# A change to a kernel

A Trainium2 kernel in raw Bass. Each change is traced through the code before it is run; then its result is given, and at the end why.

## The inputs

From the reference program:

~~~python
kernel_name = 'mk_adaln_d2_jaxref_r8_9cff30'
~~~

The reference program's inputs, by name, type and shape:

~~~text
L0_attn_x: float32 [2, 1024, 128]
L0_attn_norm_w: float32 [2, 128]
L0_attn_Win: float32 [2, 512, 128]
L0_attn_conv_w: float32 [2, 256, 4]
L0_attn_conv_b: float32 [2, 256]
L0_attn_Wx: float32 [2, 96, 256]
L0_attn_Wdt: float32 [2, 256, 64]
L0_attn_bdt: float32 [2, 256]
L0_attn_A_log: float32 [2, 256, 16]
L0_attn_Dp: float32 [2, 256]
L0_attn_Wout: float32 [2, 128, 256]
L0_ffn_Wq: float32 [128, 1024]
L0_ffn_bq: float32 [1024]
L0_ffn_Wk: float32 [128, 1024]
L0_ffn_bk: float32 [1024]
L0_ffn_Wv: float32 [128, 1024]
L0_ffn_bv: float32 [1024]
L0_ffn_Wr: float32 [128, 16]
L0_ffn_br: float32 [16]
L0_ffn_Wo: float32 [256, 128]
L0_ffn_bo: float32 [128]
L0_c: float32 [2, 128]
L0_wmod: float32 [128, 768]
L1_attn_Wqkv: float32 [384, 128]
L1_attn_bqkv: float32 [384]
L1_attn_Wr: float32 [257, 8]
L1_attn_br: float32 [257]
L1_ffn_router_w: float32 [128, 8]
L1_ffn_router_b: float32 [8]
L1_ffn_w1: float32 [8, 128, 1024]
L1_ffn_b1: float32 [8, 1024]
L1_ffn_w2: float32 [8, 512, 128]
L1_ffn_b2: float32 [8, 128]
L1_c: float32 [2, 128]
L1_wmod: float32 [128, 768]
~~~

## The kernel

This version passes the check below. Parts that the changes do not touch are left out, as marked.

~~~python
from contextlib import ExitStack
import concourse.bass as bass
from concourse import mybir
F32 = mybir.dt.float32
BF16 = mybir.dt.bfloat16
U32 = mybir.dt.uint32
ALU = mybir.AluOpType
ACT = mybir.ActivationFunctionType
AX = mybir.AxisListType
P = 128
NB = 2
SEQ = 1024
TOK = NB * SEQ
D = 128
CH = 512
NCH = TOK // CH
# ... lines 17 to 19 left out
NH2 = ED // P
NS = 16
RK = 64
NCONV = 4
# ... lines 24 to 30 left out
    def sb(self, stack, name, shape, dt=F32):
        return stack.enter_context(self.nc.sbuf_tensor(name, shape, dt))
    def sem(self, name):
        handle = self.nc.alloc_semaphore(name=name)
        self.sems.append(handle)
        return handle
# ... lines 37 to 40 left out
def chunk(c):
    return slice(c * CH, (c + 1) * CH)
def constants_and_modulation(nc, core, T, A):
    with ExitStack() as st:
        cT = core.sb(st, "cT", [P, 2, NB])
        silu_c = core.sb(st, "silu_c", [P, 2, NB])
        wmod = core.sb(st, "wmod", [P, 2, 6 * D])
        sign = core.sb(st, "gate_sign", [P, 2, 2, NB])
        size = core.sb(st, "gate_size", [P, 2, 2, NB])
# ... lines 50 to 52 left out
        block = st.enter_context(nc.Block())
# ... lines 54 to 61 left out
        def _(pool):
            pool.memset(T["mean_w"][:, :], 1.0 / D).then_inc(const_ready, 1)
            pool.memset(T["ones_bf"][:, :], 1.0).then_inc(const_ready, 1)
            pool.memset(T["ones"][:, :], 1.0).then_inc(const_ready, 1)
            pool.memset(T["eps"][:, :], EPS).then_inc(const_ready, 1)
            pool.memset(T["ident"][:, :], 0.0).then_inc(const_ready, 1)
            pool.wait_ge(const_ready, 5)
            pool.affine_select(out=T["ident"][:, :], in_=T["ident"][:, :], compare_op=ALU.not_equal, fill=1.0,
                               base=0, pattern=[[-1, P]], channel_multiplier=1).then_inc(const_ready, 1)
            pool.wait_ge(const_ready, 6)
            pool.tensor_copy(T["ident_bf"][:, :], T["ident"][:, :]).then_inc(const_ready, 1)
# ... lines 73 to 87 left out
        def _(dve):
            mod = T["mod"]
            dve.wait_ge(mod_summed, 1)
            dve.tensor_copy(mod[:, :, :, :].rearrange("p l j b -> p (l j b)"), T["ps"][:, 0, 0:2 * 6 * NB])\
# ... lines 92 to 95 left out
            dve.tensor_scalar(scales, scales, 1.0, None, ALU.add).then_inc(mod_step, 1)
            dve.tensor_scalar(sign[:, :, :, :], gates, 0.0, 2.0, ALU.is_ge, ALU.mult).then_inc(mod_step, 1)
            dve.scalar_tensor_tensor(out=size[:, :, :, :], in0=gates, scalar=-1.0, in1=gates,
                                     op0=ALU.mult, op1=ALU.max).then_inc(mod_step, 1)
            dve.wait_ge(mod_step, 4)
            dve.tensor_scalar(size[:, :, :, :], size[:, :, :, :], 0.25, None, ALU.max).then_inc(mod_step, 1)
# ... lines 102 to 108 stand in the diff
    return mm
# ... lines 110 to 124 stand in the diff
        def _(pe):
            for c in range(NCH):
                if residual is not None:
                    pe.wait_ge(x_added, c + 1)
                pe.matmul(ps[:, c, :], T["mean_w"][:, :], x[:, chunk(c)], start=True, stop=True).then_inc(mean_ready, 1)
            for c in range(NCH):
# ... lines 131 to 139 stand in the diff
                act.wait_ge(centred, c + 1)
                act.activation(sq[:, chunk(c)], cen[:, chunk(c)], ACT.Square).then_inc(squared, 1)
            act.wait_ge(var_ready, 1)
            act.activation(rstd[:, :], ps[:, 4, 0:NT], ACT.Sqrt, bias=T["eps"][:, 0:1]).then_inc(std_ready, 1)
            for c in range(NCH):
                b = c * CH // SEQ
                act.wait_ge(normed, c + 1)
                act.activation(dst[:, chunk(c)], cen[:, chunk(c)], ACT.Identity, bias=mod[:, layer, part, b:b + 1])\
                   .then_inc(done, 1)
        @block.vector
        def _(dve):
            if residual is not None:
                src, l, j = residual
                for c in range(NCH):
                    b = c * CH // SEQ
                    dve.scalar_tensor_tensor(out=x[:, chunk(c)], in0=src[:, chunk(c)], scalar=mod[:, l, j, b:b + 1],
                                             in1=x[:, chunk(c)], op0=ALU.mult, op1=ALU.add).then_inc(x_added, 1)
            for c in range(NCH):
                dve.wait_ge(mean_ready, c + 1)
# ... lines 159 to 168 stand in the diff
                dve.wait_ge(spread, c + 1)
                dve.scalar_tensor_tensor(out=cen[:, chunk(c)], in0=cen[:, chunk(c)],
                                         scalar=mod[:, layer, part + 1, b:b + 1], in1=ps[:, c, :],
                                         op0=ALU.mult, op1=ALU.mult).then_inc(normed, 1)
# ... lines 173 to 181 left out
def mamba_layer(nc, core, T, A, L, bc_dram):
    h, ps = T["hT"], T["ps"]
    n = f"m{L}_"
    with ExitStack() as st:
        def sb(name, shape, dt=F32):
            return core.sb(st, n + name, shape, dt)
        def sem(name):
            return core.sem(n + name)
# ... lines 190 to 194 left out
        chan = sb("chan", [P, NH2, NCONV + 3 + NS])
        TAP, CB, BDT, DP, AL = 0, NCONV, NCONV + 1, NCONV + 2, NCONV + 3
        rate = sb("rate", [P, NH2, NS])
        diag_d = sb("diag_d", [P, NH2, P])
        silu_z = sb("silu_z", [P, NH2, TOK])
        xs = sb("xs", [P, NH2, TOK])
        delta = sb("delta", [P, NH2, TOK])
        du = sb("du", [P, NH2, TOK])
        decay = sb("decay", [P, 2, NH2, SEQ])
        drive = sb("drive", [P, 2, NH2, SEQ])
        PADW = NCONV - 1 + SEQ
        work = sb("work", [P, NH2 * NB * PADW])
        pad = work[:, :].rearrange("p (m b t) -> p m b t", m=NH2, b=NB)
# ... lines 208 to 211 left out
        xn = hs[:, :, :].rearrange("p m t -> p (m t)")
        rs = bc[:, 0, :, :].rearrange("p m t -> p (m t)")
        dbc = bc[0:RK + 2 * NS, 1, :, :].rearrange("p m t -> p (m t)")
        parts = work[:, 0:3 * TOK // 2].bitcast(BF16).rearrange("p (k t) -> p k t", k=3)
# ... lines 216 to 222 stand in the diff
        factor_order = [(2 * len(factors) * p + 2 * i + j, 2 * p + j, i)
# ... lines 224 to 230 stand in the diff
        pad_zero, conv_step, conv_done, xs_ready = sem("padzero"), sem("convstep"), sem("conv"), sem("xs")
        small = sem("small")
        neg = sem("neg")
        dbc_ready, dt_copied, split_step = sem("dbc"), sem("dt"), sem("split")
        bc_stored = [sem(f"bcstored{b}") for b in range(NB)]
        du_late = sem("du_late")
        dl_ready, ab_ready, ex_ready = (sem(x) for x in ("dl", "abs", "exp"))
        rows_ready = [[sem(f"{v}rows{i}") for i in range(2)] for v in "bc"]
        row_spread, row_copied = [sem("bspread"), sem("cspread")], [sem("bcopied"), sem("ccopied")]
        decay_ready, drive_ready = sem("decay"), sem("drive")
        scanned, multiplied, y_summed = sem("scanned"), sem("multiplied"), sem("ysum")
        y_init, gated, out_ready, added = sem("yinit"), sem("gated"), sem("out"), sem("added")
        block = st.enter_context(nc.Block())
# ... lines 244 to 253 left out
        def _(sp):
            sp.dma_start(win[:, :], A["win"][L]).then_inc(loaded, 16)
            sp.dma_start(normw[:, :], A["normw"][L]).then_inc(loaded, 16)
            sp.dma_start(chan[:, :, :], A["chan"][L].rearrange("(m p) k -> p m k", p=P)).then_inc(loaded, 16)
            sp.dma_start(wx[:, :, :], A["wx"][L].rearrange("(m p) r -> p m r", p=P)).then_inc(loaded, 16)
            sp.dma_start(wdt[:, :], A["wdt"][L]).then_inc(loaded, 16)
            sp.dma_start(wout[:, :, :], A["wout"][L].rearrange("(m p) d -> p m d", p=P)).then_inc(loaded, 16)
# ... lines 261 to 274 left out
        def _(pool):
            for m in range(NH2):
                pool.memset(pad[:, m, :, 0:NCONV - 1], 0.0).then_inc(pad_zero, 1)
            pool.wait_ge(loaded, 96)
            for m in range(NH2):
                pool.tensor_scalar(diag_d[:, m, :], T["ident"][:, :], chan[:, m, DP:DP + 1], None, ALU.mult)\
# ... lines 281 to 302 left out
            for b in range(NB):
                if b:
                    pool.wait_ge(du_late, 2)
                with pool.Fori(0, NS // 2) as i:
                    for s in range(2):
# ... lines 308 to 310 left out
                        pool.tensor_tensor(drive[:, s, :, :], du[:, :, b * SEQ:(b + 1) * SEQ],
                                           bc[:, B_, s:s + 1, :].broadcast_to([P, NH2, SEQ]), ALU.mult).then_inc(drive_ready, 1)
        @block.tensor
        def _(pe):
            for c in range(NCH):
# ... lines 316 to 324 stand in the diff
                for m in range(4):
                    if c == 0 and m == 0:
                        pe.wait_ge(normed, NCH)
                    if c >= 2:
                        pe.wait_ge(z_ready, 2 * (c - 1))
                        pe.wait_ge(xc_copied, 2 * (c - 1))
                    pe.matmul(ps[:, (c % 2) * 4 + m, :], win[:, m * P:(m + 1) * P], xn[:, chunk(c)],
                              start=True, stop=True).then_inc(proj_ready, 1)
            pe.wait_ge(z_ready, 8)
            pe.wait_ge(xc_copied, 8)
            for b in range(NB):
                pe.wait_ge(xs_ready, 2 * b + 2)
                for c in (2 * b, 2 * b + 1):
                    for m in range(NH2):
                        mm = pe.matmul(ps[0:RK + 2 * NS, c, :], wx[:, m, :], xs[:, m, chunk(c)],
                                       start=(m == 0), stop=(m == NH2 - 1))
                    mm.then_inc(dbc_ready, 1)
                pe.wait_ge(dt_copied, 2 * b + 2)
                for m in range(NH2):
                    u = b * NH2 + m
                    for c in range(2):
                        mm = pe.matmul(ps[:, (4 + 2 * u + c) % 8, :], wdt[:, m * P:(m + 1) * P],
                                       dbc[0:RK, chunk(2 * b + c)], start=True, stop=True)
# ... lines 348 to 351 left out
            def spread(v, s, turn, before):
                pe.wait_ge(rows_ready[v][s], 16 * turn)
                if not isinstance(before, int) or before:
                    pe.wait_ge(row_copied[v], before)
                for c in range(2):
                    mm = pe.matmul(ps[:, 4 + 2 * v + c, :], T["ones_bf"][0:3, :],
                                   rows[:, v, s, c * CH:(c + 1) * CH], start=True, stop=True)
                mm.then_inc(row_spread[v], 1)
            def start_sums(b):
                for m in range(NH2):
                    for c in range(2):
                        mm = pe.matmul(ps[:, 2 * m + c, :], diag_d[:, m, :], xs[:, m, chunk(2 * b + c)],
# ... lines 364 to 368 left out
            spread(B_, 0, 1, 0)
            spread(C_, 0, 1, 0)
            spread(B_, 1, 1, 1)
            spread(B_, 0, 2, 2)
            spread(C_, 1, 1, 1)
            for b in range(NB):
                def step(g, n, s, live):
                    turn = lambda k: (g - s) // 2 + (s + k) // 2 + 1
                    for m in range(NH2):
                        pe.wait_ge(multiplied, 2 * g + 5 + m)
                        for c in range(2):
                            mm = pe.matmul(ps[:, 2 * m + c, :], T["ident"][:, :], prod[:, s, m, c * CH:(c + 1) * CH],
                                           start=False, stop=False, skip_group_check=True)
                        if m == 0 and live(3):
                            spread(B_, 1 - s, turn(3), g + 3)
                    mm.then_inc(y_summed, 1)
                    if live(2):
                        spread(C_, s, turn(2), g + 2)
                steps(pe, b, step)
                pe.wait_ge(gated, 2 * (b + 1))
                for c in range(2):
                    for m in range(NH2):
                        mm = pe.matmul(ps[:, c, :], wout[:, m, :], silu_z[:, m, chunk(2 * b + c)],
# ... lines 392 to 396 left out
        @block.scalar
        def _(act):
            for c in range(NCH):
                act.activation(rs[:, chunk(c)], h[:, chunk(c)], ACT.Square).then_inc(squared, 1)
# ... lines 401 to 406 stand in the diff
                       .then_inc(z_ready, 1)
            act.wait_ge(loaded, 96)
            for b in range(NB):
                for m in range(NH2):
# ... lines 411 to 415 left out
            def exponential(u):
                q = slice(u * SEQ, (u + 1) * SEQ)
                bank = (4 + 2 * u) % 8
                act.wait_ge(dl_ready, u + 1)
                act.wait_ge(vmax, u + 1)
                act.activation(flat[:, q].rearrange("p (a t) -> p a t", a=2), ps[:, bank:bank + 2, :], ACT.Abs,
# ... lines 422 to 436 left out
            def copy_row(v, s, spread, used, uses):
                act.wait_ge(row_spread[v], spread)
                act.wait_ge(used, uses)
                act.activation(bc[:, v, s, :].rearrange("p (c t) -> p c t", t=CH), ps[:, 4 + 2 * v:6 + 2 * v, :],
                               ACT.Copy).then_inc(row_copied[v], 1)
# ... lines 442 to 450 left out
                    copy_row(C_, s, g + 3, multiplied, 2 * g + 2)
                steps(act, b, step)
        @block.vector
        def _(dve):
# ... lines 455 to 474 stand in the diff
                t = xs[:, m, b * SEQ:(b + 1) * SEQ]
                dve.wait_ge(xc_copied, 4 * b + 4)
                dve.tensor_scalar(t, pad[:, m, b, 0:SEQ], chan[:, m, TAP:TAP + 1], None, ALU.mult)\
                   .then_inc(conv_step, 1)
                for k in range(1, NCONV):
                    dve.wait_ge(conv_step, n + k)
                    last = dve.scalar_tensor_tensor(out=t, in0=pad[:, m, b, k:k + SEQ],
                                                    scalar=chan[:, m, TAP + k:TAP + k + 1], in1=t,
                                                    op0=ALU.mult, op1=ALU.add)
                    if k < NCONV - 1:
                        last.then_inc(conv_step, 1)
                last.then_inc(conv_done, 1)
            def copy_dbc(c):
                dve.wait_ge(dbc_ready, c + 1)
                dve.tensor_copy(dbc[:, chunk(c)], ps[0:RK + 2 * NS, c, :]).then_inc(dt_copied, 1)
            def positive(u):
                b, m = divmod(u, NH2)
                bank = (4 + 2 * u) % 8
                dve.wait_ge(dl_ready, u + 1)
                dve.tensor_scalar(du[:, m, b * SEQ:(b + 1) * SEQ].rearrange("p (a t) -> p a t", a=2),
                                  ps[:, bank:bank + 2, :], chan[:, m, BDT:BDT + 1], 0.0, ALU.add, ALU.max)\
# ... lines 496 to 508 left out
            for k, u, i in factor_order:
# ... lines 510 to 512 left out
                b, m = divmod(u, NH2)
# ... lines 514 to 518 left out
                dve.scalar_tensor_tensor(out=flat2[:, q], in0=hs[:, u % 2, :], scalar=factors[i][1],
                                         in1=flat2[:, q] if i else flat[:, q], op0=ALU.add, op1=ALU.mult)\
                   .then_inc(log_step, 1)
                if i == len(factors) - 1 and u % 2:
                    for v in (u - 1, u):
                        dve.wait_ge(log_step, k + v - u + 1)
                        q = slice(v * SEQ, (v + 1) * SEQ)
                        dve.tensor_tensor(delta[:, v % 2, t], flat2[:, q], du[:, v % 2, t], ALU.add).then_inc(delta_ready, 1)
# ... lines 527 to 529 left out
            for m in range(NH2):
                dve.wait_ge(delta_ready, 3 + m)
                dve.tensor_tensor(du[:, m, SEQ:TOK], delta[:, m, SEQ:TOK], xs[:, m, SEQ:TOK], ALU.mult).then_inc(du_late, 1)
# ... lines 533 to 536 left out
            def add_output(b):
                for c in range(2):
                    dve.wait_ge(out_ready, 2 * b + c + 1)
                    tt = chunk(2 * b + c)
                    dve.tensor_tensor(h[:, tt], h[:, tt], ps[:, c, :], ALU.add).then_inc(added, 1)
            def step(g, n, s, live):
                dve.wait_ge(drive_ready, g + 3)
                for m in range(NH2):
                    dve.wait_ge(decay_ready, 2 * g + 1 + m)
                    dve.wait_ge(multiplied, 2 * g + 3 + m)
                    dve.tensor_tensor_scan(hs[:, m, :], decay[:, s, m, :], drive[:, s, m, :], 0.0,
                                           ALU.mult, ALU.add).then_inc(scanned, 1)
# ... lines 549 to 565 left out
N_HEAD, N_ACT, DH = 16, 4, 64
NT_B = SEQ // P
def route_heads(nc, core, T, A):
    h, ps = T["hT"], T["ps"]
    with ExitStack() as st:
        def sb(name, shape, dt=F32):
            return core.sb(st, "r_" + name, shape, dt)
        wr, br, bo = sb("wr", [P, N_HEAD]), sb("br", [NB, N_HEAD]), sb("bo", [P, 1])
        hsum, logit, nmax = sb("hsum", [P, NB]), sb("logit", [NB, N_HEAD]), sb("nmax", [NB, 1])
# ... lines 575 to 577 left out
        loaded, step, act_step, pe_step, moved = (core.sem("r_" + x) for x in ("loaded", "dve", "act", "pe", "moved"))
        block = st.enter_context(nc.Block())
        @block.sync
        def _(sp):
            sp.dma_start(wr[:, :], A["wr"]).then_inc(loaded, 16)
            for b in range(NB):
                sp.dma_start(br[b:b + 1, :], A["br"]).then_inc(loaded, 16)
            sp.dma_start(bo[:, :], A["bo"]).then_inc(loaded, 16)
# ... lines 586 to 590 left out
        def _(pe):
            pe.wait_ge(loaded, 64)
# ... lines 593 to 600 left out
        def _(act):
            act.wait_ge(step, 5)
            act.activation(dist[:, :], logit[:, :], ACT.Exp, bias=nmax[:, :], accum_out=total[:, 0:1]).then_inc(act_step, 1)
# ... lines 604 to 607 left out
        def _(dve):
            for b in range(NB):
                dve.tensor_reduce(hsum[:, b:b + 1], h[:, b * SEQ:(b + 1) * SEQ], AX.X, ALU.add).then_inc(step, 1)
            dve.wait_ge(pe_step, 1)
            dve.scalar_tensor_tensor(out=logit[:, :], in0=ps[0:NB, 0, 0:N_HEAD], scalar=1.0 / SEQ, in1=br[:, :],
                                     op0=ALU.mult, op1=ALU.add).then_inc(step, 1)
            dve.wait_ge(step, 3)
            dve.max(top[:, :], logit[:, :]).then_inc(step, 1)
# ... lines 616 to 627 left out
            dve.scalar_tensor_tensor(out=ez[:, :], in0=ez[:, :], scalar=float(N_HEAD - N_ACT), in1=total[:, 1:2],
                                     op0=ALU.mult, op1=ALU.add).then_inc(step, 1)
# ... lines 630 to 637 left out
def chosen_heads(nc, core, T, A):
    x, h, ps = T["xT"], T["hT"], T["ps"]
    with ExitStack() as st:
        def sb(name, shape, dt=F32):
            return core.sb(st, "a_" + name, shape, dt)
        def sem(name):
            return core.sem("a_" + name)
# ... lines 645 to 774 left out
        def _(dve):
# ... lines 776 to 780 left out
            for b in range(NB):
                xb = x[:, b * SEQ:(b + 1) * SEQ]
                dve.tensor_scalar(xb, xb, T["gate_bo"][:, b:b + 1], None, ALU.add).then_inc(bo_added, 1)
                with dve.Fori(0, PAIRS) as i:
# ... lines 785 to 828 left out
                    for c in range(2):
                        dve.wait_ge(x_added, 2 * g + 1 + c)
                        xc = x[:, chunk(2 * b + c)]
                        dve.scalar_tensor_tensor(out=xc, in0=ps[:, 6 + c, :], scalar=T["mod"][:, 0, 5, b:b + 1], in1=xc,
                                                 op0=ALU.mult, op1=ALU.add).then_inc(x_added, 1)
# ... lines 834 to 845 left out
def relative_parts(nc, core, T, A, dram, v, wstack):
    h, ps = T["hT"], T["ps"]
    with ExitStack() as st:
        def sb(name, shape, dt=F32):
            return core.sb(st, "p_" + name, shape, dt)
        def sem(name):
            return core.sem("p_" + name)
# ... lines 853 to 859 left out
        loaded, q_ready, k_ready, v_ready = sem("loaded"), sem("q"), sem("k"), sem("v")
# ... lines 861 to 865 left out
        def _(sp):
            sp.dma_start(w[:, :, :], A["wqkv1"]).then_inc(loaded, 16)
            sp.dma_start(cols[:, :], A["cols1"]).then_inc(loaded, 16)
            sp.dma_start(bv[:, :], A["bv1"]).then_inc(loaded, 16)
            sp.dma_start(table[:, :], A["table"]).then_inc(loaded, 16)
            sp.dma_start(brow[:, :], A["brow"]).then_inc(loaded, 16)
            sp.dma_start(edge[:, :], A["table_edge"]).then_inc(loaded, 16)
# ... lines 873 to 894 left out
        def _(pe):
            pe.wait_ge(loaded, 96)
# ... lines 897 to 907 left out
        def _(act):
            for a in range(3):
                act.wait_ge(full_ready, a + 1)
                act.activation(part[:, a, 0, :], full[:, a, :], ACT.Copy).then_inc(p1, 1)
            for a in range(3):
                act.wait_ge(r1, a + 1)
                act.activation(part[:, a, 1, :], full[:, a, :], ACT.Copy).then_inc(p2, 1)
            for a in range(3):
                act.wait_ge(r2, a + 1)
                act.activation(part[:, a, 2, :], full[:, a, :], ACT.Copy).then_inc(p3, 1)
        @block.vector
        def _(dve):
            banks = lambda ap: ap.rearrange("p (c t) -> p c t", t=CH)
            dve.wait_ge(q_ready, 1)
            dve.tensor_scalar(banks(full[:, Q_, :]), ps[:, 0:4, :], cols[:, 0:1], None, ALU.add).then_inc(full_ready, 1)
# ... lines 923 to 926 left out
            dve.tensor_scalar(full[:, KL_, :], scaled[:, :], cols[:, 2:3], None, ALU.add).then_inc(full_ready, 1)
            dve.tensor_scalar(full[:, KR_, :], scaled[:, :], cols[:, 3:4], None, ALU.add).then_inc(full_ready, 1)
# ... lines 929 to 952 left out
def relative_attention(nc, core, T, A, dram, v, wstack, oacc):
    ps = T["ps"]
    with ExitStack() as st:
        def sb(name, shape, dt=F32):
            return core.sb(st, "l_" + name, shape, dt)
        def sem(name):
            return core.sem("l_" + name)
# ... lines 960 to 992 left out
        def _(sp):
            for a in range(3):
                const = dram["const"][(ONES, LEFT, RIGHT)[a]]
                sp.dma_start(stack[a][BIAS_ROWS, :, :], const.unsqueeze(1).broadcast_to([NP3, NSL, SEQ])).then_inc(rows_set, 16)
# ... lines 997 to 999 left out
            sp.dma_start(qb[BIAS_ROWS, :, :], dram["const"][ONES].unsqueeze(1).broadcast_to([NP3, 2, SEQ])).then_inc(rows_set, 16)
# ... lines 1001 to 1052 left out
        def _(pool):
# ... lines 1054 to 1067 left out
            def place_v(g, s2):
                if not isinstance(g, int) or g:
                    pool.wait_ge(weighed, NT_B * g - NT_B + 2)
                pool.tensor_copy(vhead[:, s2, :, VAT:VAT + HD].unsqueeze(2), v[:, :, bass.ds(g, 1), :]).then_inc(v_placed, 1)
# ... lines 1072 to 1091 left out
        def _(pe):
            ident = T["ident"]
# ... lines 1094 to 1121 left out
            def second_scores(g, t, s4):
# ... lines 1123 to 1125 left out
                bank = 2 + 2 * (t % 2)
# ... lines 1127 to 1194 left out
        def _(act):
            act.sem_inc(rel_copied, 1)
            act.sem_inc(expd, 2)
            def copy_rel(g, k, s2):
# ... lines 1199 to 1201 left out
                act.activation(rel[:, s2, k, :], ps[:, 7, 0:NREL], ACT.Copy).then_inc(rel_copied, 1)
            def copy_max(g):
# ... lines 1204 to 1206 left out
                act.activation(nrow[:, :], ps[0:NP3 * NT_B, 7, 0:P // 2].bitcast(BF16), ACT.Copy).then_inc(n_copied, 1)
# ... lines 1208 to 1213 left out
            def exponentials(g, t):
                act.wait_ge(s2_ready, NT_B * (g + 4) + t + 1)
                act.wait_ge(weighed, NT_B * g + t + 1)
                bank = 2 + 2 * (t % 2)
# ... lines 1218 to 1220 left out
            def body(g, q, live, per):
# ... lines 1222 to 1230 left out
                act.activation(outT[0:VW, :], ps[0:VW, 6, :], ACT.Copy).then_inc(out_copied, 1)
# ... lines 1232 to 1235 left out
        def _(dve):
# ... lines 1237 to 1239 left out
            def maxima(g, t, s4):
# ... lines 1241 to 1250 left out
                dve.tensor_tensor_reduce(junk[:, 0:hi - lo], s1[:, lo:hi], band[:, s4, t, off:off + hi - lo], 1.0, LOWEST,
                                         ALU.add, ALU.max, seen[:, 0, t:t + 1]).then_inc(maxed, 1)
# ... lines 1253 to 1266 left out
            def normalise(g):
                sums = ps[:, 6, :].rearrange("p (j c x) -> p c j x", j=CH // P, x=VAT)[:, 0:2, :, :]
                dve.wait_ge(o_turned, g + 1)
                dve.reciprocal(inv[:, :].rearrange("p (c j) -> p c j", c=2).unsqueeze(3), sums[:, :, :, HD:HD + 1]).then_inc(inverted, 1)
                dve.wait_ge(inverted, g + 1)
                for c in range(2):
                    half = slice(c * (CH // P), (c + 1) * (CH // P))
                    ins = dve.tensor_tensor(oacc[:, half, bass.ds(g, 1), :].rearrange("p t o d -> p t (o d)"),
                                            sums[:, c, :, 0:HD], inv[:, half].unsqueeze(2).broadcast_to([P, CH // P, HD]), ALU.mult)
# ... lines 1276 to 1286 left out
def add_heads(nc, core, T, oacc):
    x, ps = T["xT"], T["ps"]
    with ExitStack() as st:
        turned, added = core.sem("h_turned"), core.sem("h_added")
        block = st.enter_context(nc.Block())
        @block.tensor
        def _(pe):
            for c in range(NCH):
                b, o = divmod(c, 2)
                for j in range(4):
                    mm = pe.transpose(ps[:, c, j * P:(j + 1) * P],
                                      oacc[:, 4 * o + j, b * H1:(b + 1) * H1, :].rearrange("p g d -> p (g d)"), T["ident"][:, :])
                mm.then_inc(turned, 1)
        @block.vector
        def _(dve):
            for c in range(NCH):
                b = c * CH // SEQ
                dve.wait_ge(turned, c + 1)
                dve.scalar_tensor_tensor(out=x[:, chunk(c)], in0=ps[:, c, :], scalar=T["mod"][:, 1, 2, b:b + 1],
                                         in1=x[:, chunk(c)], op0=ALU.mult, op1=ALU.add).then_inc(added, 1)
def second_attention(nc, core, T, A, dram):
    with ExitStack() as st:
        v = core.sb(st, "v1", [P, NT_B, NG, HD])
        wstack = core.sb(st, "wstack", [KPOS, NREL], BF16)
        oacc = core.sb(st, "oacc", [P, NT_B, NG, HD])
# ... lines 1312 to 1314 left out
NE, HID = 8, 512
HF = HID // P
NT = TOK // P
ST = NT + NE - 1
BIASES = 2 * HID + D
def experts(nc, core, T, A, dram, out):
    x, h, ps = T["xT"], T["hT"], T["ps"]
    with ExitStack() as st:
        def sb(name, shape, dt=F32):
            return core.sb(st, "e_" + name, shape, dt)
        def sem(name):
            return core.sem("e_" + name)
# ... lines 1327 to 1333 stand in the diff
        rank = sb("rank", [P, NT + 1, NE])
        full, tiles, ends = sb("full", [P, NE, NT]), sb("tiles", [P, NE]), sb("ends", [P, NE])
        slot, index = sb("slot", [P, NT]), sb("index", [P, NT], U32)
        passed, owner = sb("passed", [1, ST, NE]), sb("owner", [1, ST])
        expert_of = sb("expert_of", [1, ST + 1], U32)
        ht, zero = sb("ht", [P, NT, D]), sb("zero", [P, D])
        hrow, hx = sb("hrow", [P, 2, D]), sb("hx", [P, 2, P])
        sig, hid, hidT = sb("sig", [P, 2, HID]), sb("hid", [P, 2, HID]), sb("hidT", [P, 2, HF, P])
        y, yt = sb("y", [P, ST, D]), sb("yt", [P, NT, D])
        loaded, w_loaded, b_loaded, b_split, b_moved = (sem(n) for n in ("loaded", "w", "b", "bsplit", "bmoved"))
        constants, routed, step, ranked, h_turned, ht_ready = (sem(n) for n in ("const", "routed", "step", "ranked", "hturned", "ht"))
# ... lines 1345 to 1347 left out
        y_stored, gathered = sem("y_stored"), [sem(f"gathered{c}") for c in range(NCH)]
        turned, x_ready, stored = sem("turned"), sem("x"), sem("stored")
        block = st.enter_context(nc.Block())
        def slot_tiles(eng, body):
            with eng.Fori(0, (ST - 3) // 2) as i:
                for u in range(2):
                    body(2 * i + u, u, i, lambda k: True)
            for j in range(ST - 3, ST):
                body(j, j % 2, j // 2, lambda k: j + k < ST)
# ... lines 1357 to 1363 stand in the diff
              .then_inc(cleared, 16)
            for e in range(NE):
                sp.dma_start(w1[:, e, :], A["w1"][e]).then_inc(w_loaded, 16)
                sp.dma_start(w2[:, e, :, :], A["w2"][e].rearrange("(k p) d -> p k d", p=P)).then_inc(w_loaded, 16)
# ... lines 1368 to 1370 left out
            sp.wait_ge(scattered, 16 * NT)
# ... lines 1372 to 1375 left out
            for c in range(NCH):
                sp.wait_ge(x_ready, c + 1)
                sp.dma_start(out[:, chunk(c)], x[:, chunk(c)]).then_inc(stored, 16)
            sp.wait_ge(stored, 16 * NCH)
        @block.gpsimd
        def _(pool):
# ... lines 1382 to 1392 left out
            for t in range(NT):
# ... lines 1394 to 1404 left out
            for t in range(NT):
                pool.indirect_dma_start(out=yt[:, t, :], out_offset=None, in_=dram["y_sorted"],
                                        in_offset=bass.IndirectOffsetOnAxis(ap=index[:, t:t + 1], axis=0))\
                    .then_inc(gathered[t // 4], 16)
        @block.tensor
        def _(pe):
# ... lines 1411 to 1418 stand in the diff
                    t = 4 * c + j
                    mm = pe.transpose(ps[:, 4 + c, j * P:(j + 1) * P], h[:, t * P:(t + 1) * P], ident[:, :])
                mm.then_inc(h_turned, 1)
            pe.wait_ge(constants, 3)
            pe.wait_ge(step, 6)
            pe.matmul(ps[:, 1, 0:NT * NE], before[:, :], mask[:, :, :].rearrange("p t e -> p (t e)"), start=True, stop=False,
                      skip_group_check=True)
            for t in range(NT):
                mm = pe.matmul(ps[:, 1, (t + 1) * NE:(NT + 1) * NE].rearrange("p (t e) -> p t e", e=NE), T["ones"][:, :],
                               mask[:, t:t + 1, :].broadcast_to([P, NT - t, NE]), start=False, stop=False, skip_group_check=True)
# ... lines 1429 to 1431 left out
            pe.wait_ge(w_loaded, 32 * NE)
            pe.wait_ge(b_moved, 16 * NP3)
            def turn(s, turns):
                pe.wait_ge(row_loaded[s], 16 * turns)
                pe.transpose(ps[:, 6, 0:P], hrow[:, s, :], ident[:, :]).then_inc(t_ready, 1)
            def expert(j):
                return pe.value_load(expert_of[0:1, bass.ds(j, 1)], min_val=0, max_val=NE - 1)
            def hidden(half, s, e, ready):
                cols = slice(half * HID, (half + 1) * HID)
                bank = ps[:, 2 * half + s, :]
                pe.matmul(bank, hx[:, s, :], w1[:, bass.ds(e, 1), cols].rearrange("p o n -> p (o n)"), start=True, stop=False)
                pe.matmul(bank, T["ones_bf"][0:NP3, :], brows[:, bass.ds(e, 1), cols].rearrange("p o n -> p (o n)"),
# ... lines 1444 to 1450 left out
            def tile(j, s, i, live):
# ... lines 1452 to 1458 left out
                for f in range(HF):
                    mm = pe.transpose(ps[:, 4, f * P:(f + 1) * P], hid[:, s, f * P:(f + 1) * P], ident[:, :])
# ... lines 1461 to 1475 left out
            for c in range(NCH):
# ... lines 1477 to 1479 left out
                for j in range(4):
                    mm = pe.transpose(ps[:, c, j * P:(j + 1) * P], yt[:, 4 * c + j, :], ident[:, :])
                mm.then_inc(turned, 1)
        @block.scalar
        def _(act):
            act.sem_inc(sig_ready, 1)
            act.sem_inc(y_copied, 1)
            for c in range(NCH):
                act.wait_ge(h_turned, c + 1)
                act.activation(ht[:, 4 * c:4 * c + 4, :].rearrange("p t d -> p (t d)"), ps[:, 4 + c, :], ACT.Copy)\
                   .then_inc(ht_ready, 1)
            def copy_hx(s, turned):
                act.wait_ge(t_ready, turned)
                act.activation(hx[:, s, :], ps[:, 6, 0:P], ACT.Copy).then_inc(hx_ready, 1)
# ... lines 1494 to 1500 left out
            def tile(j, s, i, live):
# ... lines 1502 to 1504 left out
                act.activation(y[:, bass.ds(j, 1), :].rearrange("p o d -> p (o d)"), ps[:, 5, 0:D], ACT.Copy).then_inc(y_copied, 1)
# ... lines 1506 to 1509 left out
        def _(dve):
# ... lines 1511 to 1513 left out
            for k in range(NP3):
                if k:
                    dve.wait_ge(b_split, 2 * k)
                dve.tensor_copy(bpart[:, k, :], bias[:, :]).then_inc(b_split, 1)
                if k < NP3 - 1:
                    dve.wait_ge(b_split, 2 * k + 1)
# ... lines 1520 to 1526 stand in the diff
            dve.wait_ge(constants, 3 + ST)
            dve.tensor_tensor(logit[:, :, :], logit[:, :, :], spread(top[:, :].unsqueeze(2)), ALU.is_lt).then_inc(step, 1)
            dve.wait_ge(step, 3)
            dve.scalar_tensor_tensor(out=logit[:, :, :], in0=logit[:, :, :], scalar=float(NE),
                                     in1=spread(count[:, 0:NE].unsqueeze(1)), op0=ALU.mult, op1=ALU.add).then_inc(step, 1)
            dve.wait_ge(step, 4)
            dve.tensor_reduce(top[:, :], logit[:, :, :], AX.X, ALU.min).then_inc(step, 1)
            dve.wait_ge(step, 5)
            dve.tensor_tensor(mask[:, :, :], logit[:, :, :], spread(top[:, :].unsqueeze(2)), ALU.is_equal).then_inc(step, 1)
            dve.wait_ge(ranked, 1)
            dve.tensor_copy(rank[:, :, :].rearrange("p t e -> p (t e)"), ps[:, 1, 0:(NT + 1) * NE]).then_inc(step, 1)
            dve.wait_ge(step, 7)
            dve.scalar_tensor_tensor(out=full[:, :, :], in0=rank[:, NT, :].unsqueeze(2).broadcast_to([P, NE, NT]), scalar=1.0 / P,
                                     in1=count[:, 0:NT].unsqueeze(1).broadcast_to([P, NE, NT]), op0=ALU.mult, op1=ALU.is_gt)\
               .then_inc(step, 1)
            dve.wait_ge(step, 8)
            dve.tensor_reduce(tiles[:, :], full[:, :, :], AX.X, ALU.add).then_inc(step, 1)
            dve.wait_ge(step, 9)
            dve.tensor_tensor_scan(ends[:, :], T["ones"][:, 0:NE], tiles[:, :], 0.0, ALU.mult, ALU.add).then_inc(step, 1)
# ... lines 1546 to 1548 left out
            dve.scalar_tensor_tensor(out=rank[:, 0:NT, :], in0=spread(tiles[:, :].unsqueeze(1)), scalar=float(P),
                                     in1=rank[:, 0:NT, :], op0=ALU.mult, op1=ALU.add).then_inc(step, 1)
            dve.wait_ge(step, 12)
            dve.tensor_tensor(rank[:, 0:NT, :], rank[:, 0:NT, :], mask[:, :, :], ALU.mult).then_inc(step, 1)
            dve.wait_ge(step, 13)
            dve.tensor_reduce(slot[:, :], rank[:, 0:NT, :], AX.X, ALU.add).then_inc(step, 1)
            dve.wait_ge(step, 14)
            dve.tensor_copy(index[:, :], slot[:, :]).then_inc(step, 1)
            dve.tensor_tensor(passed[:, :, :], ends[0:1, :].unsqueeze(1).broadcast_to([1, ST, NE]),
                              count[0:1, :].unsqueeze(2).broadcast_to([1, ST, NE]), ALU.is_le).then_inc(step, 1)
            dve.wait_ge(step, 16)
            dve.tensor_reduce(owner[:, :], passed[:, :, :], AX.X, ALU.add).then_inc(step, 1)
            dve.wait_ge(step, 17)
            dve.tensor_scalar(expert_of[:, 0:ST], owner[:, :], float(NE - 1), None, ALU.min).then_inc(step, 1)
# ... lines 1563 to 1573 left out
            for c in range(NCH):
                dve.wait_ge(turned, c + 1)
                b = c * CH // SEQ
                dve.scalar_tensor_tensor(out=x[:, chunk(c)], in0=ps[:, c, :], scalar=T["mod"][:, 1, 5, b:b + 1],
                                         in1=x[:, chunk(c)], op0=ALU.mult, op1=ALU.add).then_inc(x_ready, 1)
def build(nc, A, out):
    with ExitStack() as whole:
        core = Core(nc, whole)
        T = {}
        for name, shape, dt in [("xT", [P, TOK], F32), ("hT", [P, TOK], F32), ("mean_w", [P, P], F32),
                                ("ones", [P, P], F32), ("ones_bf", [P, P], BF16), ("ident_bf", [P, P], BF16), ("ident", [P, P], F32),
# ... lines 1585 to 1587 left out
        T["ps"] = whole.enter_context(nc.psum_tensor("ps", [P, 8, CH], F32))
# ... lines 1589 to 1651 left out
~~~

## The check

Each version is built for the chip and then run in the instruction-level simulator with its race detector on. The run must end, and the outputs must be finite and agree with the reference within bounds. A version can fail by a data race, a semaphore race, a deadlock, NaN or inf, wrong values, a read of memory that it has not written, or a refusal by the build. The simulator fills memory that was never written with NaN and refuses most reads of bytes that still belong to an earlier tile.

## Change 1, to the kernel above

~~~diff
--- before.py
+++ after.py
@@ -102,7 +102,13 @@
             dve.wait_ge(mod_step, 5)
             dve.scalar_tensor_tensor(out=gates, in0=sign[:, :, :, :], scalar=-1.0, in1=size[:, :, :, :],
                                      op0=ALU.add, op1=ALU.mult).then_inc(mod_step, 1)
-def column_means(pe, T, sq, c, bank, first_wait=None):
+def spread_column(pe, T, column, c):
+    for j in range(CH // P):
+        t = c * (CH // P) + j
+        mm = pe.matmul(T["ps"][:, c, j * P:(j + 1) * P], column[:, t:t + 1].broadcast_to([P, P]), T["ident"][:, :],
+                       start=True, stop=True)
+    return mm
+def column_means(pe, T, sq, c, bank):
     for j in range(CH // P):
         t = c * (CH // P) + j
         mm = pe.matmul(T["ps"][:, bank, t:t + 1], sq[:, t * P:(t + 1) * P], T["mean_w"][:, 0:1], start=True, stop=True)
@@ -110,15 +116,13 @@
 def layernorm(nc, core, T, name, layer, part, dst, residual=None):
     x, ps, mod = T["xT"], T["ps"], T["mod"]
     NT = TOK // P
-    TC = CH // P
     with ExitStack() as st:
         cen = core.sb(st, name + "_centred", [P, TOK])
         sq = core.sb(st, name + "_square", [P, TOK])
-        diag = core.sb(st, name + "_diag", [P, TOK])
         rstd = core.sb(st, name + "_rstd", [P, NT])
         mean_ready, centred, squared = core.sem(name + "_mean"), core.sem(name + "_centred"), core.sem(name + "_squared")
         var_ready, std_ready, rstd_ready = core.sem(name + "_var"), core.sem(name + "_std"), core.sem(name + "_rstd")
-        diag_ready, spread = core.sem(name + "_diag"), core.sem(name + "_spread")
+        spread = core.sem(name + "_spread")
         normed, done, x_added = core.sem(name + "_normed"), core.sem(name + "_done"), core.sem(name + "_residual")
         block = st.enter_context(nc.Block())
         @block.tensor
@@ -131,9 +135,9 @@
                 pe.wait_ge(squared, c + 1)
                 mm = column_means(pe, T, sq, c, 4)
             mm.then_inc(var_ready, 1)
-            for c in range(NCH):
-                pe.wait_ge(diag_ready, (c + 1) * TC)
-                pe.matmul(ps[:, c, :], T["ones"][:, :], diag[:, chunk(c)], start=True, stop=True).then_inc(spread, 1)
+            pe.wait_ge(rstd_ready, 1)
+            for c in range(NCH):
+                spread_column(pe, T, rstd, c).then_inc(spread, 1)
         @block.scalar
         def _(act):
             for c in range(NCH):
@@ -159,10 +163,6 @@
                 dve.tensor_tensor(cen[:, chunk(c)], x[:, chunk(c)], ps[:, c, :], ALU.subtract).then_inc(centred, 1)
             dve.wait_ge(std_ready, 1)
             dve.reciprocal(rstd[:, :], rstd[:, :]).then_inc(rstd_ready, 1)
-            dve.wait_ge(rstd_ready, 1)
-            for t in range(NT):
-                dve.tensor_scalar(diag[:, t * P:(t + 1) * P], T["ident"][:, :], rstd[:, t:t + 1], None, ALU.mult)\
-                   .then_inc(diag_ready, 1)
             dve.wait_ge(centred, NCH)
             for c in range(NCH):
                 b = c * CH // SEQ
@@ -216,7 +216,6 @@
         BCR = slice(RK, RK + 2 * NS)
         flat = decay[:, :, :, :].rearrange("p s m t -> p (s m t)")
         flat2 = drive[:, :, :, :].rearrange("p s m t -> p (s m t)")
-        rdiag = drive[:, 0, :, :].rearrange("p m t -> p (m t)")
         rstd = sb("rstd", [P, TOK // P])
         slope, factors = log1p_factors()
         shifts = sb("log_shifts", [P, len(factors)])
@@ -224,7 +223,7 @@
                         for p in range(NB) for i in range(len(factors)) for j in range(2)]
         MORE_AT = 2
         loaded = sem("loaded")
-        diag_ready, spread_ready = sem("diag"), sem("spread")
+        spread_ready = sem("spread")
         vmax, sq_ready, log_step, delta_ready, du_ready = (sem(x) for x in ("vmax", "sq", "log", "delta", "du"))
         squared, ms_ready, std_ready, rstd_ready, normed = (sem(x) for x in ("squared", "ms", "std", "rstd", "normed"))
         proj_ready, z_ready, xc_copied = sem("proj"), sem("z"), sem("xc")
@@ -316,9 +315,9 @@
                 pe.wait_ge(squared, c + 1)
                 mm = column_means(pe, T, rs, c, 4)
             mm.then_inc(ms_ready, 1)
-            for c in range(NCH):
-                pe.wait_ge(diag_ready, (c + 1) * (CH // P))
-                pe.matmul(ps[:, c, :], T["ones"][:, :], rdiag[:, chunk(c)], start=True, stop=True).then_inc(spread_ready, 1)
+            pe.wait_ge(rstd_ready, 1)
+            for c in range(NCH):
+                spread_column(pe, T, rstd, c).then_inc(spread_ready, 1)
             pe.wait_ge(loaded, 96)
             for c in range(NCH):
                 pe.wait_ge(normed, c + 1)
@@ -401,6 +400,12 @@
             act.wait_ge(ms_ready, 1)
             act.activation(rstd[:, :], ps[:, 4, 0:TOK // P], ACT.Sqrt, bias=T["eps"][:, 0:1]).then_inc(std_ready, 1)
             for c in range(NCH):
+                if c >= 2:
+                    for m in range(NH2):
+                        act.wait_ge(pad_zero, 2)
+                        act.wait_ge(proj_ready, 4 * c + 1 + m)
+                        act.activation(pad[:, m, 1, NCONV - 1 + (c - 2) * CH:NCONV - 1 + (c - 1) * CH],
+                                       ps[:, (c % 2) * 4 + m, :], ACT.Copy).then_inc(xc_copied, 1)
                 for m in range(NH2):
                     act.wait_ge(proj_ready, 4 * c + 3 + m)
                     act.activation(silu_z[:, m, chunk(c)], ps[:, (c % 2) * 4 + NH2 + m, :], ACT.Silu)\
@@ -455,20 +460,15 @@
             dve.wait_ge(loaded, 96)
             dve.wait_ge(std_ready, 1)
             dve.reciprocal(rstd[:, :], rstd[:, :]).then_inc(rstd_ready, 1)
-            dve.wait_ge(rstd_ready, 1)
-            for t in range(TOK // P):
-                dve.tensor_scalar(rdiag[:, t * P:(t + 1) * P], T["ident"][:, :], rstd[:, t:t + 1], None, ALU.mult)\
-                   .then_inc(diag_ready, 1)
             for c in range(NCH):
                 dve.wait_ge(spread_ready, c + 1)
                 dve.scalar_tensor_tensor(out=xn[:, chunk(c)], in0=h[:, chunk(c)], scalar=normw[:, 0:1],
                                          in1=ps[:, c, :], op0=ALU.mult, op1=ALU.mult).then_inc(normed, 1)
             dve.wait_ge(pad_zero, 2)
-            for c in range(NCH):
-                b, o = divmod(c, 2)
+            for c in range(2):
                 for m in range(NH2):
                     dve.wait_ge(proj_ready, 4 * c + 1 + m)
-                    dve.tensor_copy(pad[:, m, b, NCONV - 1 + o * CH:NCONV - 1 + (o + 1) * CH],
+                    dve.tensor_copy(pad[:, m, 0, NCONV - 1 + c * CH:NCONV - 1 + (c + 1) * CH],
                                     ps[:, (c % 2) * 4 + m, :]).then_inc(xc_copied, 1)
             def convolve(b, m):
                 n = (NCONV - 1) * (b * NH2 + m)
@@ -1327,7 +1327,7 @@
         w1, w2 = sb("w1", [P, NE, 2 * HID]), sb("w2", [P, NE, HF, D])
         bias, bpart = sb("bias", [NE, BIASES]), sb("bpart", [NE, NP3, BIASES], BF16)
         brows = sb("brows", [NP3, NE, BIASES], BF16)
-        rw, rb = sb("rw", [P, NE]), sb("rb", [1, NE])
+        rw, rb = sb("rw", [P, NE]), sb("rb", [P, NE])
         logit, top, mask = sb("logit", [P, NT, NE]), sb("top", [P, NT]), sb("mask", [P, NT, NE])
         count = sb("count", [P, ST])
         before = sb("before", [P, P])
@@ -1357,7 +1357,7 @@
         @block.sync
         def _(sp):
             sp.dma_start(rw[:, :], A["router_w"]).then_inc(loaded, 16)
-            sp.dma_start(rb[:, :], A["router_b"]).then_inc(loaded, 16)
+            sp.dma_start(rb[:, :], A["router_b"].broadcast_to([P, NE])).then_inc(loaded, 16)
             sp.dma_start(bias[:, :], A["biases"]).then_inc(b_loaded, 16)
             sp.wait_ge(constants, 2)
             sp.dma_start(dram["h_sorted"].rearrange("(t p) d -> p t d", p=P), zero[:, :].unsqueeze(1).broadcast_to([P, ST, D]))\
@@ -1411,8 +1411,7 @@
             ident = T["ident"]
             pe.wait_ge(loaded, 32)
             for t in range(NT):
-                pe.matmul(ps[:, 0, t * NE:(t + 1) * NE], h[:, t * P:(t + 1) * P], rw[:, :], start=True, stop=False)
-                mm = pe.matmul(ps[:, 0, t * NE:(t + 1) * NE], T["ones"][0:1, :], rb[:, :], start=False, stop=True)
+                mm = pe.matmul(ps[:, 0, t * NE:(t + 1) * NE], h[:, t * P:(t + 1) * P], rw[:, :], start=True, stop=True)
             mm.then_inc(routed, 1)
             for c in range(NCH):
                 for j in range(4):
@@ -1520,7 +1519,9 @@
                     dve.tensor_tensor(bias[:, :], bias[:, :], bpart[:, k, :], ALU.subtract).then_inc(b_split, 1)
             spread = lambda ap: ap.broadcast_to([P, NT, NE])
             dve.wait_ge(routed, 1)
-            dve.tensor_copy(logit[:, :, :].rearrange("p t e -> p (t e)"), ps[:, 0, 0:NT * NE]).then_inc(step, 1)
+            dve.wait_ge(loaded, 32)
+            dve.tensor_tensor(logit[:, :, :], ps[:, 0, 0:NT * NE].rearrange("p (t e) -> p t e", e=NE),
+                              spread(rb[:, :].unsqueeze(1)), ALU.add).then_inc(step, 1)
             dve.wait_ge(step, 1)
             dve.tensor_reduce(top[:, :], logit[:, :, :], AX.X, ALU.max).then_inc(step, 1)
             dve.wait_ge(step, 2)
~~~

### Trace

1. The hunks, in order.
 - `spread_column` is new: four matmuls per chunk c into `ps[:, c, :]`, stationary `column[:, t:t+1].broadcast_to([P, P])`, moving `T["ident"]`. `column_means` loses `first_wait`.
 - layernorm: `diag`, `TC` and `diag_ready` go. PE waits `rstd_ready` 1 and spreads `rstd` into banks 0 to 3. DVE loses the diag loop and its `rstd_ready` wait.
 - mamba: `rdiag` (a view of `drive`) and `diag_ready` go, with the same spread from `rstd`.
 - mamba ACT: for c = 2, 3 it copies two PSUM banks into `pad[:, m, 1, ...]` and increments `xc_copied`.
 - mamba DVE: its copies shrink to c = 0, 1, into `pad[:, m, 0, ...]`, also on `xc_copied`.
 - experts: `rb` becomes [P, NE], loaded by a broadcast DMA. The bias matmul goes, and DVE adds `rb` while leaving bank 0.

2. Does `spread_column` give the same value? A matmul computes lhsT.T @ rhs. With lhsT[k, m] = column[k, t] and rhs the identity, out[m, n] = column[n, t]. For c = 0, t is 0 to 3; for c = 3, t is 12 to 15, inside the 16 columns of `rstd`. The old ones-by-diag product gave the same rows. Each of the four `start=True` matmuls clears the bank's written bits but not its data (the Trainium skill, PSUM), and none accumulates, so columns written earlier stay. The closing increment sits on the fourth matmul; TensorE matmuls complete in program order, so it covers the other three.

3. Layernorm: may PE overwrite bank c while DVE still reads the means? The means are read by `...ps[:, c, :], ALU.subtract).then_inc(centred, 1)`. ACT waits `centred` c+1 and increments `squared`. PE waits `squared` up to 4 and increments `var_ready`; ACT's Sqrt increments `std_ready`; DVE's reciprocal increments `rstd_ready`; PE waits it. The chain covers all four reads and the write of `rstd`. The removed DVE wait protected only the diag loop's read; the remaining DVE work reads `cen`, `mod` and `ps[:, c, :]` behind `spread`. Closed.

4. Mamba spread: bank 4 is read by the Sqrt before `std_ready`, hence before `rstd_ready`. Banks 0 to 3 are spread, then read by DVE for `xn`; the projection waits `pe.wait_ge(normed, NCH)` before its first write to bank 0. `drive` loses only an early writer and its reader; `flat2` is written at i = 0 reading `flat`, so nothing printed needs the old diagonal. Closed.

5. Counts on `xc_copied`. DVE makes 2 increments for c = 0 and 2 for c = 1; ACT makes 2 for c = 2 and 2 for c = 3; the total is 8, as `pe.wait_ge(xc_copied, 8)` needs.
 Is there a cycle? ACT at c = 2 waits `proj_ready` 9, which needs PE's c = 2, m = 0; that waits `z_ready` 2 and `xc_copied` 2, from ACT's c = 0 and DVE's c = 0. At c = 3 PE waits for 4 of each, from ACT's c = 1 z copies and four increments. No cycle.

6. Who can supply the fourth increment? Before the change all eight came from DVE in one sequence, so a value of 4 meant chunks 0 and 1 were out. Now two engines add to one count.
 PE at c = 2 waits `xc_copied` 2. ACT's first increment needs `proj_ready` 9, which follows that wait, so the 2 can only be DVE's c = 0 pair. This wait is sound.
 PE at c = 3 waits `z_ready` 4 and `xc_copied` 4. ACT's sequence is z for c = 0 (`proj_ready` 3, 4), z for c = 1 (7, 8), then the new copies for c = 2 on `act.wait_ge(proj_ready, 4 * c + 1 + m)`, that is 9 and 10. These can finish once PE has issued two matmuls of c = 2.
 DVE's c = 1 copies wait `proj_ready` 5 and 6, but nothing makes ACT wait for them. PE's c = 2 waits asked only for 2, and `z_ready` is ACT's own. So 2 (DVE, c = 0) + 2 (ACT, c = 2) = 4 while DVE's c = 1 copies are still pending.

7. What follows? PE's c = 3 writes banks `(3 % 2) * 4 + m`, banks 4 to 7. DVE's c = 1 copies read banks 4 and 5. On the schedule of step 6 the matmul overwrites `xc` of chunk 1 before or during its read, also a same-bank access by two engines. The other wait in this group, `pe.wait_ge(z_ready, 4)`, covers banks 6 and 7 only, since z reads `(c % 2) * 4 + NH2 + m`.

8. A second wait has the same ambiguity: `dve.wait_ge(xc_copied, 4 * b + 4)` for b = 0 asks for 4 to see `pad[:, m, 0, ...]`. Both writers are earlier on DVE's own queue, but the skill's VectorE page says a same-engine read-after-write still needs a semaphore, and ACT's c = 2 pair can supply the count in place of DVE's c = 1 pair. For b = 1 the wait is 8, all increments, so that one is exact.

9. ACT's new copy itself: Copy from PSUM to SBUF is legal on ScalarE. For c = 2 the columns are 3 to 514, for c = 3 they are 515 to 1026, equal to PADW = 1027. The `pad_zero` columns 0 to 2 are disjoint. The chunk 2 read of banks 0 and 1 is held against later PE writes by `xc_copied` 8.

10. Experts. `rb` is filled by the second `loaded` DMA, and DVE gains `dve.wait_ge(loaded, 32)`, the full count of both DMAs (rw and rb). The add has one PSUM input and one SBUF input, shapes [P, 16, 8] both, with the stride-zero view that `count[:, 0:NE].unsqueeze(1)` already uses. `routed` sits on the last of 16 matmuls, each a complete group on 8 columns. Removing the bias matmul loses no wait. `step` still rises by one. Closed.

11. Weighing. Arithmetic, shapes, operands and the expert and layernorm parts close. What stays open is `xc_copied`: increments by DVE (c = 1) and ACT (c = 2) are unordered, and PE's wait for 4 can be met by either pair. The bank 4 and 5 overwrite is its consequence and only happens if DVE lags, whereas the ambiguous wait is there on every schedule. The forecast is a semaphore race on `xc_copied`, with a PSUM data race as the next likely label.

Verdict before the run: it fails with a semaphore race (chance of passing: 8 in 100).

### Result

The version failed with a semaphore race.

~~~text
SemaphoreRace: Activation (I-737) increments semaphore 131:m0_xc from 4 to 5 and is not ordered after DVE (I-1038)'s wait for it >= 4, which can be met by DVE (I-1034) (incremented it to 3), DVE (I-1036) (incremented it to 4) and also by DVE (I-1034) (incremented it to 3) and this update: on hardware the wait may pass after either.
~~~

## Trying a fix

Steps 6 and 8 found this. On `m0_xc`, I-1034 and I-1036 are DVE's c = 1 pair, I-1038 is `convolve`'s wait for 4, and I-737 is an ACT copy unordered with it. Holding ACT until DVE's four increments also mends PE's wait for 4 and keeps the total 8.

~~~diff
--- before.py
+++ after.py
@@ -402,4 +402,5 @@
             for c in range(NCH):
                 if c >= 2:
+                    act.wait_ge(xc_copied, 4)
                     for m in range(NH2):
                         act.wait_ge(pad_zero, 2)
~~~

Before ACT's first increment only DVE can reach 4, so every ACT increment now follows the four that the waits for 2 and 4 count. The waits for 8 still need all. DVE's c = 1 copies need only `pad_zero` and `proj_ready` 5 and 6, issued before PE's c = 2, so no cycle forms. The remaining risk is a later fault, in the spread matmuls or the router bias, which this race hid. Chance of passing: 90 in 100.

The patched version passed the check.

The patched version passed in the simulator; it was not run on a chip. The patch cures both waits for 4 and leaves the change whole, but adds an order that the data do not need: ACT's chunk 2 copies, and the z copies queued behind them, can no longer overlap DVE's chunk 1 copies. A semaphore of ACT's own would be the other place to mend. The spread and router hunks passed only together with the rest.

## Why change 1 failed

For a wait for at least a count, an increment that the wait does not count but that can stand in for a counted one, as ACT's can on `m0_xc`, must be ordered after that wait, or after the increments that it counted. Before the change DVE's one queue supplied that order.

On a chip the reported wait may do little harm: the VectorE page measured that one intervening DVE op removes the stale read. PE's c = 3 wait could cost chunk 1, by a collision or lost data.

The trace in hindsight. The forecast was right. Step 8 has the reported wait; step 6 decided it through PE's c = 3 wait, which the message does not name. The counts of steps 5 and 6 hold. The message adds that one ACT increment suffices, beside the one that brought the count to 3.

Step 7's overwrite of banks 4 and 5 stays unrun; the patched version does not have it, since ACT raises `xc_copied` only after DVE's four increments. Step 4 rests on printed lines alone, with parts of the `drive` code left out.

To carry over. When part of a sequence of increments moves to another engine, recheck every partial-count wait on that semaphore: a wait below the total may no longer say whose increments arrived, so order each of the second engine's increments that such a wait does not count after that wait, or after the increments that it counts, or give the second engine its own semaphore.
